# A change to a kernel

A Trainium2 kernel in raw Bass. Each change is traced through the code before it is run; then its result is given, and at the end why.

## The inputs

From the reference program:

~~~python
kernel_name = 'mk_gps_d1_gnn_r16_cf8a9a'
~~~

The reference program's inputs, by name, type and shape:

~~~text
x: float32 [6250, 256]
src: int32 [100000]
dst: int32 [100000]
L0_gnn_W1: float32 [256, 256]
L0_gnn_b1: float32 [256]
L0_gnn_W2: float32 [256, 256]
L0_gnn_b2: float32 [256]
L0_mix_Wq: float32 [256, 256]
L0_mix_Wkv: float32 [512, 256]
L0_mix_Wproj: float32 [256, 256]
L0_mix_bproj: float32 [256]
L0_ffn_Wr: float32 [256, 8]
L0_ffn_br: float32 [8]
L0_ffn_ln_g: float32 [8, 256]
L0_ffn_ln_b: float32 [8, 256]
L0_ffn_W1: float32 [8, 256, 1024]
L0_ffn_b1: float32 [8, 1024]
L0_ffn_W2: float32 [8, 1024, 256]
L0_ffn_b2: float32 [8, 256]
~~~

## The kernel

This version passes the check below. Parts that the changes do not touch are left out, as marked.

~~~python
import concourse.bass as bass
from concourse import mybir
from contextlib import ExitStack
# ... lines 4 to 9 stand in the diff
AX = mybir.AxisListType
DVE_ENGINE, PE_ENGINE = mybir.EngineType.DVE, mybir.EngineType.PE
P = 128
N, D, E = 6250, 256, 100000
NT = -(-N // P)
TAIL = N - (NT - 1) * P
ET = -(-E // P)
EPAD = ET * P - E
PAD_DST = 1 << 14
SPI = 17
STEPS = NT * SPI
assert STEPS >= ET + NT - 1
DX = D + 4
MID = NT * P // 2
BLOCKS = NT + STEPS - (ET + NT - 1)
PAIRS = BLOCKS // 2
# ... lines 26 to 34 stand in the diff
NX, HID = 8, 1024
KC = D // P
HC = HID // P
TS = 256
FT = (2 * N + NX * (TS - 1)) // TS
# ... lines 40 to 42 left out
assert N <= FAR
# ... lines 44 to 51 left out
SP_P, SP_W = 125, 800
assert SP_P * SP_W == E
XCH = 7
XIN = NT // XCH
assert NT % XCH == 0
# ... lines 57 to 63 stand in the diff
    def sem(name):
        if name not in sems:
            sems[name] = nc.alloc_semaphore(name=name)
        return sems[name]
    def retire(*kept):
        done = [n for n in sems if n not in kept]
        nc.clear_and_free_semaphores([sems.pop(n) for n in done])
        for n in done:
            tallies.pop(n, None)
        nc.all_engine_barrier()
    def dram(name, shape, dt):
        return nc.dram_tensor(name, shape, dt, kind="Internal").ap()
    def sb(ctx, name, shape, dt=F32):
        return ctx.enter_context(nc.sbuf_tensor(name, shape, dt))
    def banks(ctx, n):
        return [ctx.enter_context(nc.psum_tensor(f"{ctx_name[0]}_bank{i}", [P, 512], F32)) for i in range(n)]
    ctx_name = ["p"]
    tallies = {}
    def link(eng, s, ins):
        tallies[s] = tallies.get(s, 0) + 1
        ins.then_inc(sem(s), 1)
# ... lines 85 to 91 stand in the diff
    w_lo = dram("w_lo", [P, NT * SPLIT], F32)
    e_dst_rows = e_dst.rearrange("(t p) o -> t (p o)", p=P)
    e_src_rows = e_src.rearrange("(t p) o -> t (p o)", p=P)
    def by_turn(eng, body):
        body(0, 0, True)
# ... lines 97 to 101 left out
    with whole, nc.allow_non_contiguous_dma("a few columns of one word"):
        node = sb(whole, "node", [P, BLOCKS, D])
        ident = sb(whole, "ident", [P, P])
        ones = sb(whole, "ones", [P, P])
        dis = sb(whole, "dis", [P, BLOCKS])
# ... lines 107 to 114 left out
        slot_row = sb(whole, "slot_row", [P, SC], I32)
        slot_sum = sb(whole, "slot_sum", [P, SC], I32)
        slot_pick = sb(whole, "slot_pick", [P, SC, 2])
        which_i = sb(whole, "which_i", [1, FT], I32)
        acc_ctx = ExitStack()
        acc = sb(acc_ctx, "acc", [P, BLOCKS * D])
        accv = acc[:, :].rearrange("p (t d) -> p t d", d=D)
        xnv = acc[:, 0:NT * DX].rearrange("p (t d) -> p t d", d=DX)
        steps_ctx = ExitStack()
# ... lines 124 to 130 stand in the diff
        zero = sb(steps_ctx, "zero", [P, D])
        rstd0 = sb(steps_ctx, "rstd0", [P, NT])
        nmr0 = sb(steps_ctx, "nmr0", [P, NT])
        GP = (STEPS - 1) // 4
        assert GP * 4 >= ET + NT - 1
        pre_ctx = ExitStack()
        first = sb(pre_ctx, "first", [P, SG], I32)
# ... lines 138 to 144 left out
        def first_of_tiles(eng, edges, name):
            mid = edges[P * P:P * P * (SG - 1)].rearrange("(g p w) -> p g w", p=P, w=P)
            end = (ET - 1) * P
            eng.dma_start(first[1:P, 0:1], edges[P:P * P].rearrange("(p w) -> p w", w=P)[:, 0:1]).then_inc(sem(name), 16)
            eng.dma_start(first[:, 1:SG - 1, None], mid[:, :, 0:1]).then_inc(sem(name), 16)
            eng.dma_start(first[0:ET - 1 - (SG - 1) * P, SG - 1:SG],
                          edges[(SG - 1) * P * P:end].rearrange("(p w) -> p w", w=P)[:, 0:1]).then_inc(sem(name), 16)
            eng.dma_start(first[ET - 1 - (SG - 1) * P:ET - (SG - 1) * P, SG - 1:SG],
                          edges[end:end + 1].rearrange("(p w) -> p w", w=1)).then_inc(sem(name), 16)
        with ExitStack() as ph:
            ctx_name[0] = "order"
            d_pm = sb(ph, "d_pm", [SP_P, SP_W + 1], I32)
            s_pm = sb(ph, "s_pm", [SP_P, SP_W], I32)
            b_i = sb(ph, "b_i", [SP_P, SP_W + 1], I32)
# ... lines 159 to 163 left out
            rank_i = sb(ph, "rank_i", [SP_P, SP_W], I32)
# ... lines 165 to 169 left out
            flag = sb(ph, "flag", [1, 1], I32)
            padd = sb(ph, "padd", [1, EPAD], I32)
            pads = sb(ph, "pads", [1, EPAD], I32)
            ps = banks(ph, 2)
            with nc.Block() as block:
                @block.sync
                def _(sp):
                    sp.dma_start(d_pm[:, 0:SP_W], dst.rearrange("(p w) -> p w", w=SP_W)).then_inc(sem("dpm"), 16)
                    sp.wait_ge(sem("edge_mem"), 4)
                    with nc.allow_non_contiguous_dma("one word per row of edges"):
# ... lines 180 to 184 left out
                    sp.dma_start(e_dst[E:ET * P, :].rearrange("n o -> o n"), padd[:, :]).then_inc(sem("copy_d"), 16)
                    sp.dma_start(e_src[0:E, :].rearrange("(a b) o -> a (b o)", a=32),
                                 src.rearrange("(a b) -> a b", a=32)).then_inc(sem("copy_s"), 16)
                    sp.dma_start(e_src[E:ET * P, :].rearrange("n o -> o n"), pads[:, :]).then_inc(sem("copy_s"), 16)
# ... lines 189 to 191 left out
                def _(pool):
# ... lines 193 to 210 left out
                    pool.affine_select(out=tile_no[:, :], in_=tile_no[:, :], compare_op=ALU.is_gt, fill=float(PAD_DST), base=ET,
# ... lines 212 to 226 left out
                    unordered = pool.value_load(flag[0:1, 0:1], min_val=0, max_val=1)
                    with pool.If(unordered > 0):
# ... lines 229 to 231 left out
                        with pool.Fori(0, SP_W) as j:
                            pool.tensor_copy(b_i[:, 0:1], rank_i[:, bass.ds(j, 1)]).then_inc(sem("ord_col"), 1)
                            pool.tensor_copy(b_i[:, 1:2], d_pm[:, bass.ds(j, 1)]).then_inc(sem("ord_col"), 1)
                            pool.tensor_copy(b_i[:, 2:3], s_pm[:, bass.ds(j, 1)]).then_inc(sem("ord_col"), 1)
                            pool.wait_ge(sem("ord_col"), j * 3 + 3)
                            pool.nop(nofuse=True)
                            pool.indirect_dma_start(e_dst, bass.IndirectOffsetOnAxis(ap=b_i[:, 0:1], axis=0),
                                                    b_i[:, 1:2], None).then_inc(sem("ord_dma"), 16)
                            pool.indirect_dma_start(e_src, bass.IndirectOffsetOnAxis(ap=b_i[:, 0:1], axis=0),
# ... lines 241 to 243 left out
                        with nc.allow_non_contiguous_dma("one word per row of edges"):
# ... lines 245 to 247 left out
                def _(v):
# ... lines 249 to 253 left out
                    v.memset(dis[:, NT:BLOCKS], 0.0)
                    v.memset(node[:, NT - 1:BLOCKS, :], 0.0).then_inc(sem("tail0"), 1)
# ... lines 256 to 263 left out
                    unordered = v.value_load(flag[0:1, 0:1], min_val=0, max_val=1)
                    with v.If(unordered > 0):
                        link(v, "ord2", v.tensor_scalar(b_f[:, :], b_i[:, :], float(NT - 1), None, ALU.min))
# ... lines 267 to 271 left out
                        with v.Fori(0, NT) as b:
# ... lines 273 to 275 left out
                            v.tensor_tensor_scan(scan[:, :], onesr[:, :], mask[:, :], 0.0, ALU.mult, ALU.add).then_inc(sem("ord2"), 1)
# ... lines 277 to 281 left out
                            v.scalar_tensor_tensor(scan[:, :], scan[:, :], shift[:, :], mask[:, :], ALU.add, ALU.mult).then_inc(sem("ord2"), 1)
# ... lines 283 to 289 left out
                def _(t):
# ... lines 291 to 294 left out
                    unordered = t.value_load(flag[0:1, 0:1], min_val=0, max_val=1)
# ... lines 296 to 303 left out
        with ExitStack() as ph:
            ctx_name[0] = "prep"
            tb_i = sb(ph, "tb_i", [P, SG], I32)
            tb = sb(ph, "tb", [P, SG])
            before = sb(ph, "before", [P, SG, SG * P], BF16)
# ... lines 309 to 315 stand in the diff
            rows_b = sb(ph, "rows_b", [P, SG, P], BF16)
            rows_f = sb(ph, "rows_f", [P, SG, P])
            z_i = sb(ph, "z_i", [P, STEPS - 1], I32)
            hi_i = sb(ph, "hi_i0", [P, STEPS - 1], I32)
            lo_b = sb(ph, "lo_b", [P, STEPS - 1], BF16)
            hi_b = sb(ph, "hi_b", [P, STEPS - 1], BF16)
            hi_hot = sb(ph, "hi_hot", [P, HI, STEPS - 1], BF16)
# ... lines 323 to 346 left out
            with nc.Block() as block:
                @block.sync
                def _(sp):
                    full = ET // P * P
                    sp.wait_ge(sem("copy_s"), 32)
# ... lines 352 to 362 stand in the diff
                        sp.dma_start(w_g[i][:, :, :], w.rearrange("(c p) n -> p c n", p=P)).then_inc(sem("weights"), 16)
                        sp.dma_start(b_g[i][:, :], b[None, :].to_broadcast([P, D])).then_inc(sem("weights"), 16)
                    sp.dma_start(b_proj[:, :], bproj[None, :].to_broadcast([P, D])).then_inc(sem("weights"), 16)
                    with nc.allow_non_contiguous_dma("small"):
                        sp.dma_start(w_r[:, :, :], wr.rearrange("(c p) n -> p c n", p=P)).then_inc(sem("weights"), 16)
                        sp.dma_start(b_r[:, :], br[None, :].to_broadcast([P, NX])).then_inc(sem("weights"), 16)
                    sp.wait_ge(sem("words"), 16)
# ... lines 370 to 377 left out
                def _(pool):
                    pool.wait_ge(sem("copy_d"), 32)
                    for g in range(SG):
                        pool.wait_ge(sem("t_i"), g + 1)
                        at = bass.IndirectOffsetOnAxis(ap=t_i[:, g:g + 1], axis=0)
                        pool.indirect_dma_start(rows_i[:, 0, g, :], None, e_dst_rows, at).then_inc(sem("rows_d"), 16)
                    pool.wait_ge(sem("counted"), 2)
                    pool.memset(acc[:, NT * D:BLOCKS * D], 0.0).then_inc(sem("acc_tail"), 1)
                @block.vector
                def _(v):
                    v.wait_ge(sem("first"), 64)
                    v.wait_ge(sem("prep_c"), 4)
                    link(v, "prp", v.tensor_scalar(tb_i[:, :], first[:, :], 7, None, ALU.arith_shift_right))
                    link(v, "prp", v.scalar_tensor_tensor(tb[:, :], tb_i[:, :], float(NT - 1), tile_no[:, :], ALU.min, ALU.add))
# ... lines 392 to 394 left out
                                        ALU.is_ge).then_inc(sem("before"), 1)
                    tiles_before(0)
                    for g in range(SG):
                        if g + 1 < SG:
                            tiles_before(g + 1)
                        v.wait_ge(sem("tiles"), g + 1)
                        v.tensor_scalar(t_i[:, g:g + 1], ps_tiles[:, g:g + 1], -1.0, None, ALU.add).then_inc(sem("t_i"), 1)
                    v.scalar_tensor_tensor(b_s[:, :], s_no[:, :], 1.0, ps_tiles, ALU.add, ALU.subtract
                                           ).then_inc(sem("b_s"), 1)
                    v.wait_ge(sem("b_s"), 1)
                    v.wait_ge(sem("t_i"), SG)
# ... lines 406 to 413 stand in the diff
                        v.scalar_tensor_tensor(b_s2[0:n, c, :], s_no2[0:n, c, :], 1.0, ps_tiles2[0:n, 4 * c:4 * c + 4],
                                               ALU.add, ALU.subtract).then_inc(sem("b_s2"), 1)
                    for c, n in enumerate(CNT_P):
                        v.wait_ge(sem("b_s2"), c + 1)
                        v.tensor_tensor(bind[0:n, c, :, :], iota_k[0:n, None, :].to_broadcast([n, 4, NT]),
# ... lines 419 to 428 left out
                    for g in range(SG):
                        v.tensor_scalar(rows_b[:, g, :], rows_i[:, 0, g, :], b_128[:, g:g + 1], float(P),
                                        ALU.subtract, ALU.min).then_inc(sem("rows_b"), 1)
                    for j, (lo, hi) in enumerate(((0, 4 * P), (4 * P, STEPS - 1))):
# ... lines 433 to 437 left out
                    v.scalar_tensor_tensor(lo_b[:, :], hi_i[:, :], -float(LO), z_i[:, :], ALU.mult, ALU.add
                                           ).then_inc(sem("lo_b"), 1)
                    v.wait_ge(sem("hi_b"), 1)
                    for h in range(HI):
                        v.tensor_scalar(hi_hot[:, h, :], hi_b[:, :], float(h), None, ALU.is_equal).then_inc(sem("hots"), 1)
                    v.wait_ge(sem("lo_b"), 1)
                    for l in range(LO):
                        v.tensor_scalar(lo_hot[:, l, :], lo_b[:, :], float(l), None, ALU.is_equal).then_inc(sem("hots"), 1)
# ... lines 446 to 451 left out
                    v.scalar_tensor_tensor(gap[:, :], gap[:, :], float(D) / 4.0, gap[:, :], ALU.mult, ALU.mult).then_inc(sem("gap"), 1)
                    v.wait_ge(sem("gap"), 2)
                    v.wait_ge(sem("sq"), 1)
                    link(v, "prp", v.tensor_tensor(sq[:, :], sq[:, :], gap[:, :], ALU.add))
                    v.tensor_scalar(rstd0[:, :], sq[:, :], 1.0 / D, LN_EPS, ALU.mult, ALU.add).then_inc(sem("var"), 1)
# ... lines 457 to 461 left out
                    v.scalar_tensor_tensor(nmr0[:, :], mean2[:, :], -0.5, rstd0[:, :], ALU.mult, ALU.mult).then_inc(sem("nmr"), 1)
# ... lines 463 to 469 left out
                    v.tensor_tensor(by_x[:, :], rstd0[:, :], dis[:, 0:NT], ALU.mult).then_inc(sem("by"), 1)
                    v.tensor_tensor(by_1[:, :], nmr0[:, :], dis[:, 0:NT], ALU.mult).then_inc(sem("by"), 1)
                    v.wait_ge(sem("by"), 2)
                    for c in range(XIN):
                        for k in SCALE_V:
                            i = c * XCH + k
                            v.tensor_scalar(accv[:, i, :], node[:, i, :], by_x[:, i:i + 1], by_1[:, i:i + 1], ALU.mult, ALU.add
                                            ).then_inc(sem("scaled_v"), 1)
                @block.tensor
                def _(t):
                    for s in range(SG):
                        t.wait_ge(sem("before"), s + 1)
# ... lines 482 to 484 left out
                        ins.then_inc(sem("tiles"), 1)
# ... lines 486 to 493 left out
                    t.wait_ge(sem("b_s"), 1)
# ... lines 495 to 500 left out
                    for g in range(SG):
                        n = min(P, ET - g * P)
# ... lines 503 to 508 left out
                    for p in range(GP):
                        ins = t.matmul(ps[:, p * SCOL:(p + 1) * SCOL], lo_flat[:, p:LO * (STEPS - 1):GP],
                                       hi_flat[:, p:HI * (STEPS - 1):GP], start=True, stop=True)
# ... lines 512 to 529 left out
                def _(a):
# ... lines 531 to 543 left out
                    n = ET % P
                    a.activation(rows_f[:, 0:SG - 1, :], rows_i[:, 1, 0:SG - 1, :], ACT.Copy).then_inc(sem("rows_f"), 1)
                    a.activation(rows_f[0:n, SG - 1, :], rows_i[0:n, 1, SG - 1, :], ACT.Copy).then_inc(sem("rows_f"), 1)
                    for j, (lo, hi) in enumerate(((0, 4 * P), (4 * P, ET))):
# ... lines 548 to 551 left out
                    count_out(a, 0, 64, P, lambda to, of: a.activation(to, of, ACT.Copy))
                    count_out(a, 1, 160, GP, lambda to, of: a.activation(to, of, ACT.Copy))
# ... lines 554 to 559 left out
                    a.wait_ge(sem("by"), 2)
# ... lines 561 to 567 left out
        def gathers(pool, layer, rows):
            for n in range(ET):
                if n >= ROWS:
                    pool.wait_ge(sem(f"summed{layer}"), n - ROWS + NT)
                pool.indirect_dma_start(rows[:, n % ROWS, :], None, table[layer],
                                        bass.IndirectOffsetOnAxis(ap=srcs[:, n:n + 1], axis=0)
                                        ).then_inc(sem(f"slot_{n % ROWS}"), 16)
        def tiles_here(sp, layer):
# ... lines 576 to 624 stand in the diff
            return ap.rearrange("p o d -> p (o d)")
        def tile(buf, t):
            return dense(buf[:, bass.ds(t, 1), :])
        with ExitStack() as ph:
            ctx_name[0] = "l0"
            rows = sb(ph, "rows0", [P, ROWS, D])
            rows_flat = rows[:, :, :].rearrange("p r d -> p (r d)")
            sel = sb(ph, "sel0", [P, SELS, P])
            xc = sb(ph, "xc0", [P, D])
            xt = sb(ph, "xt0", [P, KC, P])
            eq = sb(ph, "eq", [P, 2 * D])
# ... lines 636 to 642 stand in the diff
                    tiles_here(sp, 0)
                @block.gpsimd
                def _(pool):
                    gathers(pool, 0, rows)
                @block.scalar
                def _(a):
                    def one(i, is_first):
                        if not is_first:
                            a.wait_ge(sem("m_xt_ps"), i)
                        a.activation(xc[:, :], tile(node, i), ACT.Identity, scale=rstd0[:, bass.ds(i, 1)],
                                     bias=nmr0[:, bass.ds(i, 1)]).then_inc(sem("m_xc"), 1)
                        a.wait_ge(sem("m_xt_ps"), i + 1)
                        a.activation(xt[:, :, :].rearrange("p c n -> p (c n)"), ps_t[:, 0:KC * P], ACT.Copy
# ... lines 656 to 659 left out
                        a.activation(eq[:, :], ps_q[:, :], ACT.Exp).then_inc(sem("m_exp"), 1)
                        if not is_first:
                            a.wait_ge(sem("m_kv"), i)
                        a.activation(vv[:, :], ps_v[:, 0:D], ACT.Copy).then_inc(sem("m_v"), 1)
                    for i in range(NT):
                        one(i, i == 0)
                @block.vector
                def _(v):
                    def between(i, k):
                        is_first = i == 0
                        if k == 8:
# ... lines 671 to 674 left out
                            v.scalar_tensor_tensor(tile(node, i), ps_q[:, 0:D], 0.0, eq[:, 0:D],
# ... lines 676 to 678 left out
                            v.scalar_tensor_tensor(qk[:, :], ps_q[:, D:2 * D], 0.0, eq[:, D:2 * D],
# ... lines 680 to 682 left out
                    for c in range(KC):
                        v.tensor_tensor(ctx_q[:, c, 0:P].rearrange("p (h d) -> p h d", d=HD),
                                        ps_c[:, c * P:(c + 1) * P].rearrange("p (h d) -> p h d", d=HD),
                                        hmask[:, c, 4 * c:4 * c + 4, None].to_broadcast([P, 4, HD]), ALU.mult
                                        ).then_inc(sem("ctx"), 1)
                        v.tensor_scalar(ks_h[:, c, :], hmask[:, c, :], ps_k[:, c:c + 1], None, ALU.mult
                                        ).then_inc(sem("ctx"), 1)
                @block.tensor
                def _(t):
                    t.wait_ge(sem("zeroed"), 1)
                    t.matmul(ps_c[:, 0:D], zero[:, 0:P], zero[:, 0:D], start=True, stop=False, skip_group_check=True)
                    t.matmul(ps_k[:, 0:KC], zero[:, 0:P], zero[:, 0:KC], start=True, stop=False, skip_group_check=True)
                    def between(i, k):
                        is_first = i == 0
                        if k == 0:
# ... lines 698 to 700 left out
                            for c in range(KC):
                                ins = t.transpose(ps_t[:, c * P:(c + 1) * P], xc[:, c * P:(c + 1) * P], ident[:, :])
                            ins.then_inc(sem("m_xt_ps"), 1)
                        if k == 3:
# ... lines 705 to 708 left out
                            for lo, n, to in ((0, 2 * D, ps_q), (2 * D, D, ps_v)):
                                for c in range(KC):
                                    ins = t.matmul(to[:, 0:n], xt[:, c, :], w_qkv[:, c, lo:lo + n],
                                                   start=(c == 0), stop=(c == KC - 1))
                            ins.then_inc(sem("m_qkv"), 1)
                        if k == 13:
                            t.wait_ge(sem("m_k"), i + 1)
                            t.wait_ge(sem("m_v"), i + 1)
                            for c in range(KC):
                                t.matmul(ps_c[:, c * P:(c + 1) * P], vv[:, c * P:(c + 1) * P], qk[:, c * P:(c + 1) * P],
                                         start=False, stop=False, skip_group_check=True)
                                ins = t.matmul(ps_k[:, c:c + 1], qk[:, c * P:(c + 1) * P], valid[:, bass.ds(i, 1)],
# ... lines 721 to 723 left out
                    t.matmul(ps_c[:, 0:D], zero[:, 0:P], zero[:, 0:D], start=False, stop=True, skip_group_check=True)
                    t.matmul(ps_k[:, 0:KC], zero[:, 0:P], zero[:, 0:KC], start=False, stop=True, skip_group_check=True
# ... lines 726 to 737 left out
        def later(eng, name, count, n, d):
            if not isinstance(n, int) or n - d >= 0:
                eng.wait_ge(sem(name), count)
        def pair(buf, n):
            return buf[:, bass.ds(n * 2, 2), :]
        def flat2(ap):
            return ap.rearrange("p h d -> p (h d)")
        def conv_scalar(a, layer, more=None, lag=LAG):
            def scale(n, q):
                later(a, f"c_t{layer}", n - 1, n, 2)
                for h in range(2):
                    a.activation(sc[q][:, h, :], tile(accv, n * 2 + h), ACT.Copy, scale=dis[:, bass.ds(n * 2 + h, 1)]
                                 ).then_inc(sem(f"c_sc{layer}"), 1)
            def body(n, q, has):
                if has(-1):
                    scale(n + 1, 1 - q)
                if has(0):
                    a.wait_ge(sem(f"c_t{layer}"), n + 1)
                    later(a, f"c_m{layer}", n - 1, n, 2)
                    a.activation(aggt[q][:, :], ps_t[q][:, :], ACT.Copy).then_inc(sem(f"c_at{layer}"), 1)
# ... lines 758 to 765 left out
        def conv_tensor(t, layer, more=None, lag=LAG):
            def body(n, q, has):
                if has(0):
                    t.wait_ge(sem(f"c_sc{layer}"), n * 2 + 2)
                    later(t, f"c_at{layer}", n - 1, n, 2)
                    for j in range(2 * KC):
                        ins = t.transpose(ps_t[q][:, j * P:(j + 1) * P], flat2(sc[q][:, :, :])[:, j * P:(j + 1) * P], ident[:, :])
# ... lines 773 to 803 left out
        with ExitStack() as ph:
# ... lines 805 to 807 left out
            bk = banks(ph, 5)
            ps_t, ps_z, ps_m = bk[0:2], bk[2:4], bk[4]
            with nc.Block() as block:
                @block.sync
                def _(sp):
                    def body(n, q, has):
                        if has(2):
                            sp.wait_ge(sem("c_u0"), n - 1)
                            sp.dma_start(table[1][bass.ds((n - 2) * 2 * P, 2 * P), :].rearrange("(h p) d -> p h d", p=P),
# ... lines 817 to 820 left out
                def _(pool):
                    def body(n, q, has):
                        if has(2):
                            pool.wait_ge(sem("c_h0"), n - 1)
                            pool.tensor_tensor(pair(accv, n - 2), hh[q][:, :].rearrange("p (h d) -> p h d", h=2),
                                               dis[:, bass.ds((n - 2) * 2, 2), None].to_broadcast([P, 2, D]), ALU.mult
# ... lines 827 to 829 left out
                def _(t):
# ... lines 831 to 836 left out
                def _(a):
# ... lines 838 to 841 left out
                def _(v):
                    slots(v, lambda n, q, has: conv_vector(v, 0, n, q, has))
        with ExitStack() as ph:
            ctx_name[0] = "l1"
            rows = sb(ph, "rows1", [P, ROWS, D])
            rows_flat = rows[:, :, :].rearrange("p r d -> p (r d)")
            sel = sb(ph, "sel1", [P, SELS, P])
            qc = sb(ph, "qc", [P, D])
            qt = sb(ph, "qt", [P, KC, P])
            qdt = sb(ph, "qdt", [P, KC, P])
            den = sb(ph, "den", [P, HEADS])
            spent = w_qkv[:, :, :].rearrange("p c n -> p (c n)")
            wraw = spent[:, 0:SPLIT]
# ... lines 855 to 862 stand in the diff
                    tiles_here(sp, 1)
                @block.gpsimd
                def _(pool):
                    gathers(pool, 1, rows)
                @block.scalar
                def _(a):
# ... lines 869 to 879 left out
                    def one(i, is_first):
# ... lines 881 to 883 left out
                        if not is_first:
                            a.wait_ge(sem("w_lo"), i)
                            for to, of in ((w_hi, whi), (w_lo, wlo)):
                                a.dma_start(to[:, (i - 1) * SPLIT:i * SPLIT], of[:, :].bitcast(F32)).then_inc(sem("w_st"), 16)
                        loads(i, is_first)
                        a.wait_ge(sem("a_t"), i + 1)
                        a.activation(qt[:, :, :].rearrange("p c n -> p (c n)"), ps_t[:, 0:KC * P], ACT.Copy
# ... lines 891 to 896 left out
                        a.activation(qdt[:, :, :].rearrange("p c n -> p (c n)"), ps_t2[:, 0:KC * P], ACT.Copy
# ... lines 898 to 901 left out
                        a.activation(mixb[:, :], ps_o[:, 0:D], ACT.Copy).then_inc(sem("a_mix"), 1)
                    for i in range(NT):
                        one(i, i == 0)
                    a.wait_ge(sem("w_lo"), NT)
                    for to, of in ((w_hi, whi), (w_lo, wlo)):
                        a.dma_start(to[:, (NT - 1) * SPLIT:NT * SPLIT], of[:, :].bitcast(F32)).then_inc(sem("w_st"), 16)
                    a.wait_ge(sem("w_st"), NT * 32)
                @block.vector
                def _(v):
                    def between(i, k):
# ... lines 912 to 915 left out
                        if k == 5:
                            v.wait_ge(sem("a_den"), i + 1)
                            v.tensor_scalar(den[:, :], ps_d[:, 0:HEADS], DEN_MIN, None, ALU.max).then_inc(sem("a_d1"), 1)
# ... lines 919 to 923 left out
                            v.tensor_tensor(qd[:, :].rearrange("p (h d) -> p h d", d=HD),
                                            tile(node, i).rearrange("p (h d) -> p h d", d=HD),
                                            den[:, :, None].to_broadcast([P, HEADS, HD]), ALU.mult
# ... lines 927 to 941 left out
                def _(t):
                    def between(i, k):
                        is_first = i == 0
                        if k == 0:
# ... lines 946 to 948 left out
                            for c in range(KC):
                                ins = t.transpose(ps_t[:, c * P:(c + 1) * P], qc[:, c * P:(c + 1) * P], ident[:, :])
                            ins.then_inc(sem("a_t"), 1)
                        if k == 3:
# ... lines 953 to 955 left out
                            for c in range(KC):
                                ins = t.matmul(ps_d[:, 0:HEADS], qt[:, c, :], ks_h[:, c, :], start=(c == 0), stop=(c == KC - 1))
                            ins.then_inc(sem("a_den"), 1)
                        if k == 8:
# ... lines 960 to 962 left out
                            for c in range(KC):
                                ins = t.transpose(ps_t2[:, c * P:(c + 1) * P], qd[:, c * P:(c + 1) * P], ident[:, :])
                            ins.then_inc(sem("a_t2"), 1)
                        if k == 11:
# ... lines 967 to 969 left out
                            for c in range(KC):
                                ins = t.matmul(ps_o[:, 0:D], qdt[:, c, :], ctx_q[:, c, :], start=(c == 0), stop=(c == KC - 1))
                            ins.then_inc(sem("a_o"), 1)
                    tensor_steps(t, 1, between)
        steps_ctx.close()
        retire(*[n for n in sems if not n.startswith("slot_")])
        with ExitStack() as ph:
# ... lines 977 to 986 left out
            pos_i, hi_i, lo_i = (sb(ph, n, [P, 2, NT], I32) for n in ("pos_i", "hi_i", "lo_i"))
# ... lines 988 to 996 left out
            stat = sb(ph, "statf", [P, BLOCKS, 6])
            rstd = sb(ph, "rstdf", [P, NT])
            both = sb(ph, "both", [P, NT])
# ... lines 1000 to 1013 left out
            n_i = sb(ph, "n_i", [P, NX], I32)
# ... lines 1015 to 1018 left out
            bk = banks(ph, 7)
            ps_t, ps_z, ps_l, ps_a, ps_b = bk[0:2], bk[2:4], bk[4], bk[5], bk[6]
            ps_xt = (ps_a, ps_b)
            with nc.Block() as block:
                @block.sync
                def _(sp):
# ... lines 1025 to 1031 left out
                    sp.dma_start(rows_x[0:1, :], acc[0:1, (BLOCKS - 2) * D:(BLOCKS - 2) * D + DX]).then_inc(sem("f_rows"), 16)
# ... lines 1033 to 1040 left out
                def _(pool):
# ... lines 1042 to 1075 left out
                def _(a):
# ... lines 1077 to 1091 left out
                    with a.Fori(0, XIN) as c:
                        for k in range(XCH):
                            i = c * XCH + k
                            a.activation(dense(xnv[:, bass.ds(i, 1), 0:D]), tile(node, i), ACT.Identity, scale=both[:, bass.ds(i, 1)],
                                         bias=nmr[:, bass.ds(i, 1)]).then_inc(sem("f_xn2"), 1)
# ... lines 1097 to 1107 left out
                def _(t):
                    for c in range(KC):
                        ins = t.matmul(ps_l[:, BLOCKS * NX:(BLOCKS + 1) * NX], ones[:, :], w_r[:, c, :],
                                       start=(c == 0), stop=(c == KC - 1))
                    ins.then_inc(sem("f_ws"), 1)
                    def router(n, q, has):
# ... lines 1114 to 1120 left out
                        if has(4):
                            t.wait_ge(sem("f_at"), n - 3)
                            for h in range(2):
                                for c in range(KC):
                                    j = h * KC + c
                                    ins = t.matmul(ps_l[:, bass.ds((n * 2 - 8 + h) * NX, NX)], xst[q][:, j * P:(j + 1) * P],
# ... lines 1127 to 1144 left out
                def _(v):
# ... lines 1146 to 1149 left out
                    def body(n, q, has):
                        conv_vector(v, 1, n, q, has)
                        if has(3):
                            v.wait_ge(sem("f_xs"), n - 2)
                            for h in range(2):
                                v.bn_stats(dense(stat[:, bass.ds((n - 3) * 2 + h, 1), :]), xs[1 - q][:, h, :]
                                           ).then_inc(sem("f_s"), 1)
                    slots(v, body, 3)
                    v.wait_ge(sem("f_s"), BLOCKS)
# ... lines 1159 to 1162 left out
                    link(v, "f_v", v.scalar_tensor_tensor(gap[:, :], gap[:, :], float(D) / 4.0, gap[:, :], ALU.mult, ALU.mult))
                    link(v, "f_v", v.tensor_tensor(sq[:, :], sq[:, :], gap[:, :], ALU.add))
                    link(v, "f_v", v.tensor_scalar(var_f[:, :], sq[:, :], 1.0 / D, None, ALU.mult))
                    link(v, "f_v", v.tensor_scalar(mean_f[:, :], mean2[:, :], 0.5, None, ALU.mult))
# ... lines 1167 to 1170 left out
                    link(v, "f_v", v.tensor_copy(w_sum[:, :], ps_l[:, BLOCKS * NX:(BLOCKS + 1) * NX]))
                    link(v, "f_v", v.tensor_tensor(eb[:, :, :], b8(mean), b49(w_sum[:, :]), ALU.mult))
# ... lines 1173 to 1176 left out
                    link(v, "f_v", v.tensor_tensor(both[:, :], rstd[:, :], rstd[:, :], ALU.mult))
                    link(v, "f_v", v.tensor_tensor(both[:, :], both[:, :], var, ALU.mult))
                    v.tensor_scalar(both[:, :], both[:, :], LN_EPS, None, ALU.add).then_inc(sem("f_var"), 1)
                    link(v, "f_v", v.tensor_tensor(lg[:, :, :], lg[:, :, :], b8(rstd[:, :]), ALU.mult))
# ... lines 1181 to 1185 left out
                    link(v, "f_v", v.tensor_tensor(both[:, :], both[:, :], rstd[:, :], ALU.mult))
                    v.scalar_tensor_tensor(nmr[:, :], mean, -1.0, both[:, :], ALU.mult, ALU.mult).then_inc(sem("f_nmr"), 1)
# ... lines 1188 to 1190 left out
                    link(v, "f_v", v.tensor_tensor(ea[:, :, :], ea[:, :, :], b8(small[:, :]), ALU.mult))
                    v.wait_ge(sem("f_c"), 8)
                    for j in range(2):
                        link(v, "f_v", v.tensor_reduce(top[:, j, :], ea[:, :, :], AX.X, ALU.max))
                        link(v, "f_v", v.tensor_tensor(eb[:, :, :], ea[:, :, :], b8(top[:, j, :]), ALU.is_equal))
                        link(v, "f_v", v.tensor_tensor(eb[:, :, :], eb[:, :, :], b49(rev[:, :]), ALU.mult))
                        link(v, "f_v", v.tensor_reduce(small[:, :], eb[:, :, :], AX.X, ALU.max))
                        link(v, "f_v", v.tensor_tensor(oh[j][:, :, :], eb[:, :, :], b8(small[:, :]), ALU.is_equal))
                        if j == 0:
                            link(v, "f_v", v.scalar_tensor_tensor(
                                ea[:, :, :].rearrange("p t e -> p (t e)"), oh[0][:, :, :].rearrange("p t e -> p (t e)"), -4.0,
                                ea[:, :, :].rearrange("p t e -> p (t e)"), ALU.mult, ALU.add))
# ... lines 1203 to 1207 left out
                    for j in range(2):
                        v.tensor_tensor(xnv[:, :, D + j], top[:, j, :], small[:, :], ALU.mult).then_inc(sem("f_w"), 1)
                    link(v, "f_v", v.tensor_tensor(ec[:, :, :], oh[0][:, :, :], oh[1][:, :, :], ALU.add))
                    v.tensor_tensor(ec[:, :, :], ec[:, :, :], b8(valid[:, :]), ALU.mult).then_inc(sem("f_m"), 1)
# ... lines 1212 to 1214 left out
                    link(v, "f_v", v.tensor_tensor_scan(incl[:, :, :].rearrange(flat), keep[:, :, :].rearrange(flat),
                                                        tot[:, :, :].rearrange(flat), 0.0, ALU.mult, ALU.add))
                    link(v, "f_v", v.tensor_scalar(n_f[:, :], incl[:, :, NT - 1], float(TS - 1), None, ALU.add))
# ... lines 1218 to 1220 left out
                    link(v, "f_v", v.tensor_tensor_scan(st[:, :], one8[:, :], n_f[:, :], 0.0, ALU.mult, ALU.add))
# ... lines 1222 to 1225 left out
                    v.tensor_scalar(which_i[:, :], which[:, :], 1.0, float(-1), ALU.mult, ALU.add).then_inc(sem("f_which"), 1)
# ... lines 1227 to 1230 left out
                    for j in range(2):
                        link(v, "f_v", v.tensor_tensor(eb[:, :, :], ea[:, :, :], oh[j][:, :, :], ALU.mult))
                        link(v, "f_v", v.tensor_reduce(small[:, :], eb[:, :, :], AX.X, ALU.add))
                        link(v, "f_v", v.tensor_tensor(small[:, :], small[:, :], valid[:, :], ALU.mult))
# ... lines 1235 to 1263 left out
                    link(v, "f_v", v.scalar_tensor_tensor(slot_no[:, :], slot_any[:, :], float(MID), slot_no[:, :],
# ... lines 1265 to 1269 left out
        with ExitStack() as ph:
# ... lines 1271 to 1286 left out
            bk = banks(ph, 6)
# ... lines 1288 to 1300 left out
            with nc.Block() as block:
                @block.sync
                def _(sp):
                    def first_half(q, e):
# ... lines 1305 to 1307 left out
                        sp.dma_start(vec[q][:, 0:O_B2], vectors[:, bass.ds(e * SMALL, O_B2)]).then_inc(sem(f"load_{q}"), 16)
# ... lines 1309 to 1314 left out
                    def one(n, q, is_first, is_last):
# ... lines 1316 to 1335 left out
                def _(a):
# ... lines 1337 to 1345 left out
                    def one(n, q, is_first, is_last):
# ... lines 1347 to 1357 left out
                def _(v):
# ... lines 1359 to 1365 left out
                    def one(n, q, is_first, is_last):
# ... lines 1367 to 1392 left out
                def _(pool):
                    def gather(n, q, is_first):
                        if not is_first:
                            pool.wait_ge(sem("e_t"), n - 1)
                        pool.tensor_copy(g_row[q][:, :], slot_row[:, bass.ds(n * 2, 2)]).then_inc(sem("e_row"), 1)
# ... lines 1398 to 1410 left out
                    def one(n, q, is_first, is_last):
# ... lines 1412 to 1418 left out
                        pool.tensor_copy(g_sum[q][:, :], slot_sum[:, bass.ds(n * 2, 2)]).then_inc(sem("e_sum"), 1)
# ... lines 1420 to 1434 left out
                def _(t):
# ... lines 1436 to 1444 left out
                    def one(n, q, is_first, is_last):
# ... lines 1446 to 1504 left out
~~~

## The check

Each version is built for the chip and then run in the instruction-level simulator with its race detector on. The run must end, and the outputs must be finite and agree with the reference within bounds. A version can fail by a data race, a semaphore race, a deadlock, NaN or inf, wrong values, a read of memory that it has not written, or a refusal by the build. The simulator fills memory that was never written with NaN and refuses most reads of bytes that still belong to an earlier tile.

## Change 1, to the kernel above

~~~diff
--- before.py
+++ after.py
@@ -4,6 +4,7 @@
 F32 = mybir.dt.float32
 F32R = mybir.dt.float32r
 I32 = mybir.dt.int32
+U16 = mybir.dt.uint16
 BF16 = mybir.dt.bfloat16
 ALU = mybir.AluOpType
 ACT = mybir.ActivationFunctionType
@@ -26,9 +27,9 @@
 assert BLOCKS % 2 == 0 and PAIRS % 2 == 0
 SG = -(-STEPS // P)
 ROWS, SELS, SOON = 56, 8, 4
-LOW = 64
+LOADED = 4
 TURN = 16
-assert ROWS > NT and ROWS <= LOW
+assert ROWS > NT and ROWS * D < 1 << 16 and BLOCKS * D < 1 << 16 and ET < 1 << 16
 ROWS_INV = (1 << 16) // ROWS + 1
 assert all((t * ROWS_INV) >> 16 == t // ROWS for t in range(ET))
 HEADS, HD = 8, 32
@@ -57,7 +58,8 @@
 LN_EPS = 1e-5
 DEN_MIN = 1e-6
 AHEAD = 6
-PSB = 3
+PSB = 4
+assert AHEAD >= PSB and SELS >= AHEAD + 1
 def gps_layer(nc, x, src, dst, wqkv, wproj, bproj, gw1, gb1, gw2, gb2, wr, br, wide, vectors, out):
     whole = ExitStack()
     sems = {}
@@ -85,7 +87,7 @@
         eng.wait_ge(sem(s), tallies[s])
     e_dst = dram("edges_dst", [ET * P, 1], I32)
     e_src = dram("edges_src", [ET * P, 1], I32)
-    tab_d = dram("step_words", [SG * P], I32)
+    tab_d = dram("step_words", [2, SG * P, 2], U16)
     table = [dram(f"rows_layer{i}", [n * P, D], F32) for i, n in enumerate((NT, BLOCKS))]
     rows_x = dram("rows_x", [1 + NT * P, DX], F32)
     w_hi = dram("w_hi", [P, NT * SPLIT], F32)
@@ -124,7 +126,7 @@
         iota_n = sb(steps_ctx, "iota_n", [P, P])
         dloc = sb(steps_ctx, "dloc", [P, SG * P])
         srcs = sb(steps_ctx, "srcs", [P, ET], I32)
-        words = sb(steps_ctx, "words", [1, SG * P], I32)
+        words = sb(steps_ctx, "words", [2, SG * P, 2], U16)
         ctx_q = sb(steps_ctx, "ctx_q", [P, KC, D])
         ks_h = sb(steps_ctx, "ks_h", [P, KC, HEADS])
         hmask = sb(steps_ctx, "hmask", [P, KC, HEADS])
@@ -309,7 +311,7 @@
             t_i = sb(ph, "t_i", [P, SG], I32)
             b_s = sb(ph, "b_s", [P, SG])
             b_128 = sb(ph, "b_128", [P, SG])
-            word_i = sb(ph, "word_i", [P, SG], I32)
+            word_i = sb(ph, "word_i", [P, 2, SG, 2], U16)
             turn_i = sb(ph, "turn_i", [P, SG], I32)
             word_f = sb(ph, "word_f", [P, SG])
             rows_i = sb(ph, "rows_i", [P, 2, SG, P], I32)
@@ -352,11 +354,13 @@
                     sp.dma_start(rows_i[:, 1, 0:SG - 1, :], e_src_rows[0:full, :].rearrange("(g p) w -> p g w", p=P)
                                  ).then_inc(sem("rows_s"), 16)
                     sp.dma_start(rows_i[0:ET - full, 1, SG - 1, :], e_src_rows[full:ET, :]).then_inc(sem("rows_s"), 16)
-                    sp.wait_ge(sem("word_i"), 1)
+                    sp.wait_ge(sem("word_i"), 4)
                     with nc.allow_non_contiguous_dma("small"):
-                        sp.dma_start(tab_d.rearrange("(g p) -> p g", p=P), word_i[:, :]).then_inc(sem("word_d"), 16)
-                    sp.wait_ge(sem("word_d"), 16)
-                    sp.dma_start(words[:, :], tab_d[None, :]).then_inc(sem("words"), 16)
+                        for k in range(2):
+                            sp.dma_start(tab_d[k, :, :].rearrange("(g p) w -> p g w", p=P), word_i[:, k, :, :]
+                                         ).then_inc(sem("word_d"), 16)
+                    sp.wait_ge(sem("word_d"), 32)
+                    sp.dma_start(words[:, :, :], tab_d).then_inc(sem("words"), 16)
                     sp.dma_start(w_qkv[:, :, :], wqkv.rearrange("(c p) n -> p c n", p=P)).then_inc(sem("weights"), 16)
                     sp.dma_start(w_proj[:, :, :], wproj.rearrange("(c p) n -> p c n", p=P)).then_inc(sem("weights"), 16)
                     for i, (w, b) in enumerate(((gw1, gb1), (gw2, gb2))):
@@ -406,8 +410,10 @@
                     link(v, "prp", v.tensor_scalar(turn_i[:, :], t_i[:, :], float(ROWS_INV), None, ALU.mult))
                     link(v, "prp", v.tensor_scalar(turn_i[:, :], turn_i[:, :], 16, None, ALU.arith_shift_right))
                     link(v, "prp", v.scalar_tensor_tensor(word_f[:, :], turn_i[:, :], -float(ROWS), t_i[:, :], ALU.mult, ALU.add))
-                    link(v, "prp", v.scalar_tensor_tensor(word_f[:, :], t_i[:, :], float(LOW), word_f[:, :], ALU.mult, ALU.add))
-                    v.tensor_scalar(word_i[:, :], word_f[:, :], float(LOW), None, ALU.add).then_inc(sem("word_i"), 1)
+                    v.tensor_scalar(word_i[:, 0, :, 0], word_f[:, :], float(D), None, ALU.mult).then_inc(sem("word_i"), 1)
+                    v.tensor_scalar(word_i[:, 0, :, 1], t_i[:, :], 1.0, None, ALU.add).then_inc(sem("word_i"), 1)
+                    for k in range(2):
+                        v.tensor_scalar(word_i[:, 1, :, k], b_s[:, :], float(D), None, ALU.mult).then_inc(sem("word_i"), 1)
                     link(v, "prp", v.tensor_scalar(b_128[:, :], b_s[:, :], float(P), None, ALU.mult))
                     v.wait_ge(sem("tiles2"), 1)
                     for c, n in enumerate(CNT_P):
@@ -576,49 +582,54 @@
             for n in range(ET):
                 sp.wait_ge(sem(f"slot_{n % ROWS}"), (n // ROWS + 1 + layer * -(-(ET - n % ROWS) // ROWS)) * 16)
                 sp.sem_inc(sem(f"here{layer}"), 1)
+        def step_bank(s):
+            return step_ps[s % PSB][:, 0:D]
         def step_select(v, layer, s):
-            if s >= SELS:
-                v.wait_ge(sem(f"summed{layer}"), s + 1 - SELS)
             v.tensor_scalar(sel[:, s % SELS, :], iota_n[:, :], dloc[:, s:s + 1], None,
                             ALU.is_equal).then_inc(sem(f"selected{layer}"), 1)
-        def block_of(s):
-            _, regs = nc.values_load_multi_w_load_instructions(words[0:1, s:s + 1], engines=(DVE_ENGINE,), min_val=LOW, max_val=ET * LOW + LOW - 1,
-                                                               skip_runtime_bounds_check_because="the count in a word is 1 to ET")
-            return ((s + 1 - (regs[0] >> 6)) * D).with_bounds(min_val=0, max_val=(BLOCKS - 1) * D)
-        def tile_of(t, s):
-            word = t.value_load(words[0:1, s:s + 1], min_val=LOW, max_val=ET * LOW + LOW - 1)
-            return ((word & (LOW - 1)) * D).with_bounds(min_val=0, max_val=(ROWS - 1) * D), word >> 6
+        def blocks_of(s):
+            _, regs = nc.values_load_multi_w_load_instructions(
+                words[1:2, s:min(s + LOADED, STEPS), 0], engines=(DVE_ENGINE,), min_val=0, max_val=(BLOCKS - 1) * D,
+                skip_runtime_bounds_check_because="a step's tile is one of the step's number or less, by less than the blocks")
+            return list(regs)
+        def tiles_of(s):
+            n = min(LOADED, STEPS - s)
+            _, regs = nc.values_load_multi_w_load_instructions(
+                words[0:1, s:s + n, :].rearrange("o s w -> o (s w)"), engines=(PE_ENGINE,), min_val=0, max_val=(ROWS - 1) * D,
+                skip_runtime_bounds_check_because="a count is 1 to ET, a place one of the buffers")
+            return [(regs[2 * i], regs[2 * i + 1]) for i in range(n)]
         def step_add(v, layer, s, block):
             v.wait_ge(sem(f"summed{layer}"), s + 1)
-            if s > 0:
-                v.wait_ge(sem(f"added{layer}"), s)
             to = acc[:, bass.ds(block, D)]
-            v.tensor_tensor(to, to, step_ps[s % PSB][:, 0:D], ALU.add).then_inc(sem(f"added{layer}"), 1)
+            v.tensor_tensor(to, to, step_bank(s), ALU.add).then_inc(sem(f"added{layer}"), 1)
         def step_sum(t, layer, s, slot, here):
-            t.wait_ge(sem(f"selected{layer}"), s + 1)
+            if s < AHEAD:
+                t.wait_ge(sem(f"selected{layer}"), s + 1)
+            else:
+                t.wait_ge(sem(f"added{layer}"), s - PSB + 1)
             t.wait_ge(sem(f"here{layer}"), here)
-            if s >= PSB:
-                t.wait_ge(sem(f"added{layer}"), s - PSB + 1)
-            t.matmul(step_ps[s % PSB][:, 0:D], sel[:, s % SELS, :], rows_flat[:, bass.ds(slot, D)], start=True, stop=True
+            t.matmul(step_bank(s), sel[:, s % SELS, :], rows_flat[:, bass.ds(slot, D)], start=True, stop=True
                      ).then_inc(sem(f"summed{layer}"), 1)
         def vector_steps(v, layer, between):
-            blocks = {s: block_of(s) for s in range(SOON)}
+            blocks = blocks_of(0)
             for s in range(AHEAD):
                 step_select(v, layer, s)
             for s in range(STEPS):
-                if s + SOON < STEPS:
-                    blocks[s + SOON] = block_of(s + SOON)
+                if s % LOADED == 1 and s + LOADED - 1 < STEPS:
+                    blocks.extend(blocks_of(s + LOADED - 1))
+                if s > 0:
+                    v.wait_ge(sem(f"added{layer}"), s)
                 if s + AHEAD < STEPS:
                     step_select(v, layer, s + AHEAD)
-                step_add(v, layer, s, blocks.pop(s))
+                step_add(v, layer, s, blocks[s])
                 if s < NT * TURN:
                     between(s // TURN, s % TURN)
         def tensor_steps(t, layer, between):
-            tiles = {s: tile_of(t, s) for s in range(SOON)}
+            tiles = tiles_of(0)
             for s in range(STEPS):
-                step_sum(t, layer, s, *tiles.pop(s))
-                if s + SOON < STEPS:
-                    tiles[s + SOON] = tile_of(t, s + SOON)
+                step_sum(t, layer, s, *tiles[s])
+                if s % LOADED == 1 and s + LOADED - 1 < STEPS:
+                    tiles.extend(tiles_of(s + LOADED - 1))
                 if s < NT * TURN:
                     between(s // TURN, s % TURN)
         def dense(ap):
@@ -636,7 +647,7 @@
             qk = sb(ph, "qk", [P, D])
             vv = sb(ph, "vv", [P, D])
             bk = banks(ph, 8)
-            step_ps, ps_t, ps_q, ps_v, ps_c, ps_k = bk[0:3], bk[3], bk[4], bk[5], bk[6], bk[7]
+            step_ps, ps_t, ps_q, ps_v, ps_c, ps_k = bk[0:PSB], bk[PSB], bk[PSB + 1], bk[PSB + 2], bk[PSB + 3], bk[PSB + 3][:, D:]
             with nc.Block() as block:
                 @block.sync
                 def _(sp):
@@ -855,8 +866,8 @@
             qd, xb, mixb = (spent[:, SPLIT + i * D:SPLIT + (i + 1) * D] for i in range(3))
             whi = sb(ph, "whi", [P, SPLIT], F32R)
             wlo = sb(ph, "wlo", [P, SPLIT], F32R)
-            bk = banks(ph, 7)
-            step_ps, ps_t, ps_d, ps_t2, ps_o = bk[0:3], bk[3], bk[4], bk[5], bk[6]
+            bk = banks(ph, PSB + 4)
+            step_ps, ps_t, ps_d, ps_t2, ps_o = bk[0:PSB], bk[PSB], bk[PSB + 1], bk[PSB + 2], bk[PSB + 3]
             with nc.Block() as block:
                 @block.sync
                 def _(sp):
~~~

### Trace

1. The diff, in order.
- Constants: adds `U16`; `LOW` gives way to `LOADED = 4`; `PSB` goes 3 to 4; one assert is rewritten and one is added.
- DRAM `step_words` becomes `[2, SG*P, 2]` U16, and SBUF `words` takes the same shape.
- `word_i` becomes `[P, 2, SG, 2]` U16. Sync waits `word_i` >= 4, makes two stores, waits `word_d` >= 32 and makes one load of `words`.
- Vector writes `word_i` with four instructions, each incrementing `word_i`.
- `step_select` loses its `summed` wait. `block_of`/`tile_of` become multi-value loads. `step_add` loses its `added` wait, which moves into `vector_steps` ahead of the select. `step_sum` waits on `selected` or on `added`, not both.
- Layer 0 banks: `step_ps` = 0..3, `ps_t`, `ps_q`, `ps_v` = 4, 5, 6; `ps_c` and `ps_k` share bank 7.
- Layer 1 banks: `PSB + 4` = 8, `step_ps` = 0..3, then four singles.

2. Constants. ET = 782, NT = 49, STEPS = 833 and SG = 7, so SG*P = 896. BLOCKS = 49 + 833 - 830 = 52. ROWS*D = 14336 and BLOCKS*D = 13312, both below 65536. AHEAD 6 >= PSB 4, and SELS 8 >= 7. The asserts hold.

3. Word table. Are all four fields written before the stores? `word_i[:, 0, :, 0]` gets place*D, `[:, 0, :, 1]` gets t_i + 1, and `[:, 1, :, k]` gets b_s*D for k = 0, 1. That is four increments against a wait of 4. `b_s` is covered by `v.wait_ge(sem("b_s"), 1)` and `t_i` by the wait for SG. The stores cover both k, and the load waits for 2*16 = 32, the full completion of both. The Trainium skill (DMA page) says the full increment means the data has landed. All bytes of `words` have a writer. The outputs are in SBUF, so the PSUM rule on narrow writes does not apply.

4. Loads by trip. `tiles_of(0)` gives s = 0..3. At s = 1 the list is extended from 4 to 7, at s = 5 from 8 to 11. At s = 829, 829 + 3 = 832 < 833, so one entry, 832, is loaded. Entry s always exists before `tiles[s]`. `blocks_of` follows the same pattern: s = 1 loads 4:8 and s = 829 loads 832:833. The declared maximum for a tile pair is 14080, above the largest count 782. The lists keep old values instead of popping them; whether the register allocator goes by last use is not shown.

5. Reuse of `sel`. Can select s + 6 overwrite a slot still being read? Slot (s+6)%8 was last used by step s - 2. At s = 2, select 8 goes to slot 0. Vector has already passed `summed` >= 2 in `step_add` of step 1, so matmul 0 has finished. At s = 400, select 406 goes to slot 6, last used by step 398, and `summed` >= 400 was passed. At s = 826, the last select, 832, goes to slot 0, used by 824, with 826 passed. The removed wait is replaced.

6. Is `sel` s written before matmul s? For s < 6, `selected` >= s + 1 is direct. For s = 6, `added` >= 3 is needed, and select 6 is issued in loop 0 ahead of add 0. Vector's later wait `added` >= 1 comes after add 0. The Vector queue is strict FIFO and add 2 is two adds later, so the matmul follows select 6 by that chain. For s = 400, `added` >= 397 means add 396 is done, and select 400 was issued before add 394. This leans on in-order completion within Vector. The Trainium skill says DVE is strict FIFO and that the next op does not start until the pipe empties, so the chain is plausible.

7. Reuse of the step banks. Matmul s writes bank s % 4, last read by add s - 4, so `added` >= s - 3 is required. For s >= 6 the else branch waits `added` >= s - 4 + 1 = s - 3. At s = 6 that is 3, so add 2 has read bank 2. At s = 832 it is 829, so add 828 is done. These close.

8. The first trips of the same loop. For s = 0..3 the banks are fresh. For s = 4, `if s < AHEAD` is true, since 4 < 6, so the only waits are `selected` >= 5 and `here`. The bank is 4 % 4 = 0, which add 0 reads through `step_bank(0)`. For s = 5 it is bank 1, read by add 1. The old code had `if s >= PSB: t.wait_ge(added, ...)` for every such step. Does `selected` >= 5 imply add 0? `vector_steps` issues selects 0..5 in `for s in range(AHEAD)` before the main loop, so `selected` reaches 6 before any add. It does not.

9. Does another wait order add 0 before matmul 4? `here` is incremented by Sync after the `slot_` semaphores of the gathers; in the printed lines neither depends on an add for the gathers that matmul 4 needs. Tensor runs `between(0, 0)` after step 0, and the transposes there take `xc`, written by Scalar. `between(0, 3)` runs after step 3 and consumes `xt`, again Scalar. Up to `xt`, Scalar's first tile waits on `m_xt_ps` only, with no `added`. Vector's first between work in layer 0 begins at k = 8. Lines 698-700 and 705-708 are partly left out, but the operands at i = 0 come from Scalar and the preparation. In layer 1, Tensor's k = 0 and k = 3 use `qc` and `qt`, from Scalar; Vector's `den` comes at k = 5, after matmul 5. No printed line orders add 0 with matmul 4.

10. Consequence. Tensor may write bank 0 on all partitions while Vector still reads bank 0, or before it reads at all. The Trainium skill (PSUM page) says a TensorE write and a VectorE read on one bank and quadrant at once raise `PSUM_COLLISION`. If Vector is late, add 0 takes step 4's sum. In actual timing add 0 may well finish first, so the values can come out right; the unordered pair stands on any schedule.

11. Shared bank 7. `ps_c[:, 0:256]` is zeroed with `start=True`, then `ps_k` at columns 256:258 with `start=True`. By the PSUM page the second clears the bits of the whole bank but not the data. The first `start=False` matmul into each `ps_c` column overwrites a zero, giving the same value as adding, and sets the bit; later ones add. `ps_k` keeps its own bits set. Both halves are written by Tensor and read by Vector at the end. Columns 256..257 lie inside 512. The values are sound.

12. Bank totals. Layer 0 has 8 banks, layer 1 has 4 + 4 = 8, so both fit. `words` grows from 3584 to 2*896*2 = 3584 bytes per partition, no change. `word_i` goes from 28 to 56 bytes. Space is not in question.

13. Weighing. The certain defect is in steps 8 and 9: with PSB = 4 and AHEAD = 6, steps 4 and 5 reuse banks 0 and 1 with no wait on the adds that read them. Layer 0 meets it first. The lesser doubts are the kept registers, the 16-bit register loads from partition 1, and the indirect ordering of `sel`. The race detector is expected to report PSUM bank 0 between Vector's add 0 and Tensor's matmul 4.

Verdict before the run: it fails with a data race (chance of passing: 17 in 100).

### Result

The version failed with a data race.

~~~text
PsumBankConflict: PSUM bank conflict (core 0): PE WRITE(l0_bank0) and the earlier DVE READ(l0_bank0) both use PSUM bank 0, partitions 0-31, and nothing orders them: the earlier instruction is DVE instruction #186 and engine PE is only synchronized with DVE instructions through #183.
Prior Instruction I-6108 : DVE TensorTensor out=[dt.float32@acc_set:R[DVE_tmp_6111][[13312, 128], [1, 256]]] in=[dt.float32@acc_set:R[DVE_tmp_6111][[13312, 128], [1, 256]], dt.float32@l0_bank0_set:[[512, 128], [1, 256]]] op=AluOpType.add  update:S[added0]++1
Current Instruction I-15057 :  PE Matmult out=[dt.float32@l0_bank0_set:[[512, 128], [1, 256]]] in=[dt.float32@rows0_set:R[PE_tmp_15055][[14336, 128], [1, 256]], dt.float32@sel0_set+512:[[1024, 128], [1, 128]]] start_tensor_calc=True stop_tensor_calc=True tile_size=(128, 128) tile_position=(0, 0)  update:S[summed0]++1
~~~

## Trying a fix

Step 8 found it. DVE #186 is add 0 on `l0_bank0`; the PE Matmult reads `sel0_set+512`, slot 4, so it is step 4. Its `selected0` wait reaches only #183, select 4. Steps 4 and 5, in both layers, need `added` as well; the `else` withholds it.

~~~diff
--- before.py
+++ after.py
@@ -606,5 +606,5 @@
             if s < AHEAD:
                 t.wait_ge(sem(f"selected{layer}"), s + 1)
-            else:
+            if s >= PSB:
                 t.wait_ge(sem(f"added{layer}"), s - PSB + 1)
             t.wait_ge(sem(f"here{layer}"), here)
~~~

Steps 4 and 5 now wait for `added` >= 1 and >= 2, so adds 0 and 1 have read banks 0 and 1 first. From Tensor those adds need only `summed` >= 1 and >= 2, so no cycle arises. Later steps keep their waits, and no space changes. What remains is what the early stop hid: the 16-bit register loads, the order of `sel` through `added` from step 6 on, and the shared bank 7. Each reads as sound, so a pass is likely. Chance of passing: 85 in 100.

The patched version passed the check.

The pass confirms, in the simulator only (no chip run), that waiting on `added` from `PSB` closes the bank reuse of steps 4 and 5 in both layers. It cures the fault: both steps keep their direct `selected` wait, and the added order is what the reuse requires. Only the freedom of those two matmuls to precede adds 0 and 1 is given up.

## Why change 1 failed

A bank's reader must be ordered before the bank's next writer; the rule comes from the message and the PSUM page of the Trainium skill. Before the change, `step_sum` always waited on `selected`, and on `added` whenever `s >= PSB`. By that page, overlapping accesses on a chip raise `PSUM_COLLISION` and can return wrong data; by the code, a late add would take the later step's sum. The chip is exposed too (not run).

The trace in hindsight. Step 8 decided it, and steps 7 and 10 hold beside it. Step 9 rested partly on left-out lines (698-700 and 705-708 among them); the message confirms for layer 0 that nothing there ordered the pair. For layer 1 the fault is read from the shared `step_sum`, since the run stopped in layer 0. Step 6 leaned on Vector's queue order for the select behind `added`. Its support from the pipe emptying is weaker than it says: the VectorE page calls that drain a start-to-start gap, not a fence for data, and lets an instruction that is not held start earlier. The patched version keeps that chain from step 6 on, with several Vector instructions between the select and the add whose count releases the matmul, and steps 4 and 5 keep a direct wait; the checker accepts this. The pass also clears, in the simulator only, the multi-value register loads, the U16 words from partition 1 and the shared bank 7.

To carry over. When two waits become alternatives chosen by the step number, test each step between the two depths: here the `added` wait must begin at `PSB`, where banks are first reused, not at `AHEAD`, where the early selects end.
